# A change to a kernel

A Trainium2 kernel in raw Bass for eight cores. Each change is traced through the code before it is run; then its result is given, and at the end why.

## The inputs

From the reference program:

~~~python
kernel_name = 'mk_hybrid_d2_jaxref_r8_0025a0'
~~~

The reference program's inputs, by name, type and shape, before any split over the cores:

~~~text
L0_attn_a_x: float32 [4, 512, 128]
L0_attn_a_Wq: float32 [128, 128]
L0_attn_a_bq: float32 [128]
L0_attn_a_Wk: float32 [128, 128]
L0_attn_a_bk: float32 [128]
L0_attn_a_Wv: float32 [128, 128]
L0_attn_a_bv: float32 [128]
L0_attn_a_Wo: float32 [128, 128]
L0_attn_a_bo: float32 [128]
L0_attn_b_w_cq: float32 [128, 96]
L0_attn_b_g_qnorm: float32 [96]
L0_attn_b_w_dq_nope: float32 [96, 512]
L0_attn_b_w_dq_rope: float32 [96, 1024]
L0_attn_b_w_ckv: float32 [128, 32]
L0_attn_b_g_kvnorm: float32 [32]
L0_attn_b_w_dk_nope: float32 [32, 512]
L0_attn_b_w_dv: float32 [32, 512]
L0_attn_b_w_krope: float32 [128, 64]
L0_attn_b_w_imp: float32 [128, 1]
L0_attn_b_w_selk: float32 [128, 1536]
L0_attn_b_w_selv: float32 [128, 512]
L0_attn_b_w_wink: float32 [128, 1536]
L0_attn_b_w_winv: float32 [128, 512]
L0_attn_b_w_gate: float32 [128, 3]
L0_attn_b_w_proj: float32 [512, 128]
L0_ffn_n1_w: float32 [128]
L0_ffn_n2_w: float32 [128]
L0_ffn_wq: float32 [128, 128]
L0_ffn_wk: float32 [128, 128]
L0_ffn_wv: float32 [128, 128]
L0_ffn_wo: float32 [128, 128]
L0_ffn_qn_w: float32 [8]
L0_ffn_kn_w: float32 [8]
L0_ffn_gate_w: float32 [4, 128]
L0_ffn_e0_up: float32 [256, 128]
L0_ffn_e0_down: float32 [128, 256]
L0_ffn_e1_w1: float32 [256, 128]
L0_ffn_e1_w2: float32 [256, 128]
L0_ffn_e1_down: float32 [128, 256]
L0_ffn_e2_l1: float32 [256, 128]
L0_ffn_e2_l2: float32 [256, 256]
L0_ffn_e2_l3: float32 [256, 256]
L0_ffn_e2_l4: float32 [128, 256]
L0_ffn_e3_down: float32 [128, 128]
L0_ffn_e3_up: float32 [256, 128]
L0_ffn_e3_out: float32 [128, 256]
L1_attn_a_Wq: float32 [128, 128]
L1_attn_a_bq: float32 [128]
L1_attn_a_Wk: float32 [128, 128]
L1_attn_a_bk: float32 [128]
L1_attn_a_Wv: float32 [128, 128]
L1_attn_a_bv: float32 [128]
L1_attn_a_Wbeta: float32 [128, 128]
L1_attn_a_bbeta: float32 [128]
L1_attn_a_Walpha: float32 [128, 128]
L1_attn_a_balpha: float32 [128]
L1_attn_b_w_qkv: float32 [128, 3072]
L1_attn_b_w_gates: float32 [128, 16]
L1_attn_b_w_out: float32 [1024, 128]
L1_ffn_weight: float32 [128, 128]
L1_ffn_bias: float32 [128]
~~~

## The kernel

This version passes the check below. Parts that the changes do not touch are left out, as marked.

~~~python
from contextlib import ExitStack
import numpy as np
from concourse import mybir
F32 = mybir.dt.float32
BF16 = mybir.dt.bfloat16
ALU = mybir.AluOpType
ACT = mybir.ActivationFunctionType
AX = mybir.AxisListType
P = 128
BATCH, SEQ, D = 4, 512, 128
CORES = 8
NT = SEQ // P
# ... lines 13 to 37 left out
    at, out = 0, {}
    for name, rows, cols in table:
# ... lines 40 to 72 left out
def ln_scalar(act, m, s, tiles=NT):
# ... lines 74 to 82 left out
def linear_attention(nc, m, x, weights, tables):
# ... lines 84 to 87 left out
    with ExitStack() as ctx:
# ... lines 89 to 92 left out
        with nc.Block() as block:
# ... lines 94 to 104 left out
            def _(pe):
# ... lines 106 to 118 left out
                for t in range(NT):
                    pe.matmul(m.ps[1 + t][:, 0:384], m.YT[:, t * P:(t + 1) * P], m.w["a_wqkv"],
                              start=False, stop=True, skip_group_check=True).then_inc(s["proj"], 1)
                def turn(g):
                    for k, pad in enumerate((m.Kp, m.Qp)):
# ... lines 124 to 130 left out
                        mm.then_inc(s["turned"], 1)
                def scores(g):
                    pe.wait_ge(s["laid"], 2 * g + 2)
                    if g:
                        pe.wait_ge(s["masked"], 4 * g)
# ... lines 136 to 140 left out
                    mm.then_inc(s["scores"], 1)
# ... lines 142 to 151 left out
                def values(g):
# ... lines 153 to 159 left out
                    pe.wait_ge(s["masked"], 4 * g + 4)
# ... lines 161 to 165 left out
                    mm.then_inc(s["numden"], 1)
# ... lines 167 to 171 left out
                for g in range(NG):
# ... lines 173 to 177 left out
                    if g + 2 == NG:
                        pe.wait_ge(s["laid"], 2 * NG)
                        for t in range(NT):
                            pe.matmul(m.ps[7][:, t * P:(t + 1) * P], m.ones[0:1, 0:P],
                                      m.w["a_brow"][:, 384:512], start=(t == 0), stop=False,
                                      skip_group_check=True)
# ... lines 184 to 187 left out
            def _(act):
# ... lines 189 to 199 left out
                def lay(g):
                    act.wait_ge(s["turned"], 2 * g + 1)
                    act.copy(keys_of(g), m.ps[6][:]).then_inc(s["laid"], 1)
                    act.wait_ge(s["turned"], 2 * g + 2)
# ... lines 204 to 211 left out
            def _(dve):
# ... lines 213 to 235 left out
                def masks(g):
                    if g >= 2:
                        dve.wait_ge(s["numden"], g - 1)
# ... lines 239 to 243 left out
                    dve.wait_ge(s["scores"], g + 1)
                    for j in range(4):
                        dve.tensor_tensor(weights_of(g, j).rearrange("p (c i) -> p c i", c=NT),
                                          m.ps[j][:].rearrange("p (c i) -> p c i", c=NT),
                                          m.t["upto"].unsqueeze(1).to_broadcast([P, NT, P]),
                                          ALU.mult).then_inc(s["masked"], 1)
# ... lines 250 to 269 left out
                pool.tensor_copy(m.identb[:], m.t["ident"])
# ... lines 271 to 282 left out
def take_numden(act, m, s, g):
    act.wait_ge(s["numden"], g + 1)
    act.copy(m.Aall[:, g, :], m.ps[5][:]).then_inc(s["numden_out"], 1)
def invert(dve, m, s, g, eps=0.0):
    dve.wait_ge(s["numden_out"], g + 1)
    if g:
        dve.wait_ge(s["normed"], g)
    dve.transpose(m.R[:], m.Aall[:, g, :]).then_inc(s["den_turned"], 1)
    dve.wait_ge(s["den_turned"], g + 1)
    dens, small = m.R[:].rearrange("p (n r) -> p n r", r=32)[:, :, 8], m.g16b[:]
    if eps:
        dve.tensor_scalar(small, dens, eps, None, ALU.add).then_inc(s["den_eps"], 1)
        dve.wait_ge(s["den_eps"], g + 1)
        dens = small
    dve.reciprocal(small, dens).then_inc(s["rden"], 1)
def widen(engine, m, s, g):
    engine.wait_ge(s["rden"], g + 1)
    engine.tensor_copy(m.A[:].rearrange("p (n r) -> p n r", r=32), m.g16b[:].unsqueeze(2).to_broadcast([P, 16, 32])
                       ).then_inc(s["rden_wide"], 1)
def turn_back(dve, m, s, g):
    dve.wait_ge(s["rden_wide"], g + 1)
    dve.transpose(m.R[:], m.A[:]).then_inc(s["spread"], 1)
def scale_nums(engine, m, s, g):
    engine.wait_ge(s["spread"], g + 1)
    engine.tensor_tensor(m.Aall[:, g, :], m.Aall[:, g, :], m.R[:], ALU.mult).then_inc(s["normed"], 1)
# ... lines 308 to 314 left out
def project(pe, m, s, bank, weights, started=False):
    for g in range(NG):
        pe.wait_ge(s["normed"], g + 1)
# ... lines 318 to 326 left out
HEAD_COLS = 1280
def unit_cols(u):
    return sum(WIDTH[kt] for kt, _ in UNITS[u])
def score_max(pe, m, q, k, before, done, tiles=range(NT), places=range(NT), bank_of=lambda m, place: m.ps[place % 2]):
    for place in places:
        before(place)
        i = tiles[place]
        bank = bank_of(m, place)
        pe.matmul(bank[:, 0:(i + 1) * P], q[:, i * P:(i + 1) * P], k[:, 0:(i + 1) * P],
                  start=True, stop=False, skip_group_check=True)
        pe.matmul(bank[:, i * P:(i + 1) * P], m.identb[:], m.mask_qk[:], start=False, stop=True,
                  skip_group_check=True).then_inc(done, 1)
def score_unit(pe, m, q, k, u, bank, done):
    for n, (kt, at) in enumerate(UNITS[u]):
        pe.matmul(bank[:, at:at + WIDTH[kt]], k[:, kt * P:(kt + 1) * P], q[:, kt * P:SEQ],
                  start=(n == 0), stop=False, skip_group_check=True)
        mm = pe.matmul(bank[:, at:at + P], m.identb[:], m.mask_kq[:], start=False, stop=True,
                       skip_group_check=True)
# ... lines 345 to 347 left out
def rms_scalar_sum(act, m, s, after=None):
# ... lines 349 to 356 left out
def rms_vector(dve, m, s):
# ... lines 358 to 360 left out
    dve.reciprocal(m.rstd[:], m.std[:]).then_inc(s["sq_rstd"], 1)
# ... lines 362 to 365 left out
def rms_tensor(pe, m, s, bank):
    for t in range(NT):
        pe.wait_ge(s["h_ready"], t + 1)
        pe.transpose(m.ps[bank][:, t * P:(t + 1) * P], m.H[:, t, :], m.ident).then_inc(s["h_turned"], 1)
# ... lines 370 to 390 left out
TURNS = head_turns()
# ... lines 392 to 398 left out
def maxima_at(n):
    early = {-1: [0, 1, 2], 0: [3], 1: [4, 5]}
    return early[n] if n in early else [n + LOOK_AHEAD] if n + LOOK_AHEAD < 16 else []
def ffn_attention(nc, m):
# ... lines 403 to 410 left out
    probs = m.big[:].rearrange("p (n c) -> p n c", c=HEAD_COLS)
# ... lines 412 to 415 left out
    with ExitStack() as ctx:
# ... lines 417 to 420 left out
        with nc.Block() as block:
# ... lines 422 to 441 left out
            def _(pe):
# ... lines 443 to 448 left out
                def turn(i):
                    what, pair, _ = TURNS[i]
# ... lines 451 to 460 left out
                    mm.then_inc(s["turned"], 1)
# ... lines 462 to 475 left out
                def second(n, units):
                    wait_laid(pe, s, TURN_AT["max", n // 2])
                    for u in units:
                        if 3 * n + u >= 2:
                            pe.wait_ge(s["probs"], 3 * n + u - 1)
                        score_unit(pe, m, queries[:, n // 2, :], keys[:, n, :], u, m.ps[2 + (3 * n + u) % 2], s["scores"])
                def values(g, tiles):
                    if g:
                        pe.wait_ge(s["numden_out"], g)
                    for kt in tiles:
                        pe.wait_ge(s["probs"], 12 * g + 10 + [kt in [i for i, _ in unit] for unit in UNITS].index(True))
# ... lines 487 to 490 left out
                    if NT - 1 in tiles:
                        mm.then_inc(s["numden"], 1)
# ... lines 493 to 521 left out
            def _(act):
# ... lines 523 to 526 left out
                for half in range(2):
# ... lines 528 to 534 left out
                    act.wait_ge(s["head_mean"], half + 1)
                    act.activation(m.hstd[:, r], m.hmean[:, r], ACT.Sqrt).then_inc(s["head_std"], 1)
                warm(act, m, ACT.Exp)
                def lay(i):
                    what, pair, _ = TURNS[i]
                    act.wait_ge(s["turned"], i + 1)
# ... lines 541 to 569 left out
                for n in range(16):
                    for u in range(3):
                        act.wait_ge(s["scores"], 3 * n + u + 1)
                        act.activation(probs[:, n % 6, UNIT_AT[u]:UNIT_AT[u] + unit_cols(u)],
                                       m.ps[2 + (3 * n + u) % 2][:, 0:unit_cols(u)], ACT.Exp, scale=scale
                                       ).then_inc(s["probs"], 1)
# ... lines 576 to 585 left out
            def _(dve):
# ... lines 587 to 597 left out
                dve.reciprocal(roots, roots).then_inc(s["ln_rstd"], 1)
# ... lines 599 to 603 left out
                def head_sums(half):
# ... lines 605 to 609 left out
                    dve.wait_ge(s["head_sum"], 2 * half + 2)
                    dve.tensor_scalar(m.hmean[:, r], flat(m.hsum)[:, r], 0.125, FFN_EPS, ALU.mult, ALU.add
                                      ).then_inc(s["head_mean"], 1)
                def norm_heads(half):
                    r = slice(64 * half, 64 * half + 64)
                    dve.wait_ge(s["head_std"], half + 1)
                    dve.reciprocal(flat(m.hsum)[:, r], m.hstd[:, r]).then_inc(s["head_rstd"], 1)
                    dve.wait_ge(s["head_rstd"], half + 1)
                    for t in (2 * half, 2 * half + 1):
                        dve.wait_ge(s["vcopy"], t + 1)
                        dve.tensor_tensor(qk[:, :, t, :, :],
                                          m.ps[1 + t][:, 0:256].rearrange("p (n j d) -> p n j d", j=2, d=8),
                                          m.hsum[:, t, :].rearrange("p (n j) -> p n j", j=2).unsqueeze(3)
                                          .to_broadcast([P, 16, 2, 8]), ALU.mult).then_inc(s["normed_qk"], 1)
# ... lines 624 to 630 left out
                def split(n, part):
# ... lines 632 to 637 left out
                    dve.tensor_copy(hi_q, q.unsqueeze(2).to_broadcast([P, rows, 3, 8])).then_inc(s["hi_q"], 1)
# ... lines 639 to 667 left out
                for n in range(16):
# ... lines 669 to 672 left out
                    for i, (what, pair, after) in enumerate(TURNS):
                        if after == n and LAID[i] != "laid":
                            dve.wait_ge(s["turned"], i + 1)
# ... lines 676 to 707 left out
def experts(nc, m, quantize_weight):
    with ExitStack() as ctx:
        s, used = sems(nc, ctx, "moe", RMS_SEMS + "gate_sum logits gmax gshift gexp gsum grec probs gt "
                       "eq eqlow rank_terms rank kept topsum topeps toprec weights hidden_sum hidden gated out_sum "
                       "mixed residual chain weight_ready weight_turned weight_laid")
        with nc.Block() as block:
# ... lines 714 to 717 left out
            def _(pe):
# ... lines 719 to 723 left out
                for n, (name, sources, w, at, func) in enumerate(HIDDEN):
# ... lines 725 to 738 left out
                    while outs and outs[0][0] == n:
# ... lines 740 to 747 left out
                        for t in range(NT):
# ... lines 749 to 751 left out
                            mm = pe.matmul(m.ps[6 + done % 2][:, r], m.hid[:, TILE[b], r],
                                           m.w[w][:, P:256], start=False, stop=True,
                                           skip_group_check=True)
                        mm.then_inc(s["out_sum"], 1)
                        done += 1
                if quantize_weight:
                    pe.wait_ge(s["weight_ready"], 1)
                    pe.wait_ge(s["hidden"], len(HIDDEN))
                    pe.transpose(m.ps[0][:, 0:P], m.PT[:, 0, P:2 * P], m.ident).then_inc(s["weight_turned"], 1)
# ... lines 761 to 779 left out
            def _(dve):
# ... lines 781 to 794 left out
                dve.reciprocal(m.g4b[:], m.g4[:]).then_inc(s["grec"], 1)
                dve.wait_ge(s["grec"], 1)
                dve.tensor_tensor(te(m.g16), te(m.g16b), over(m.g4b[:]), ALU.mult
                                  ).then_inc(s["probs"], 1)
                dve.wait_ge(s["probs"], 1)
# ... lines 800 to 822 left out
                dve.reciprocal(m.g4b[:], m.g4[:]).then_inc(s["toprec"], 1)
# ... lines 824 to 888 left out
for at, item in enumerate(maxima(0)):
# ... lines 890 to 906 left out
def latent_attention(nc, m, mw):
    scale = 96 ** -0.5
    X = m.banks[:, 0:4, :]
    with ExitStack() as ctx:
# ... lines 911 to 950 left out
        with nc.Block() as block:
# ... lines 952 to 982 left out
            def _(pe):
# ... lines 984 to 986 left out
                def put(item):
# ... lines 988 to 1010 left out
                    elif kind == "before":
# ... lines 1012 to 1014 left out
                        for t in range(1, NT):
                            mm = pe.matmul(bank[:, t:4], m.ones[:], m.small[:, 20:24 - t], start=False, stop=True,
                                           skip_group_check=True)
# ... lines 1018 to 1028 left out
                    elif kind == "max":
# ... lines 1030 to 1039 left out
                        cols = (i + 1) * P
# ... lines 1041 to 1044 left out
                        mm = pe.matmul(tiles[:, :, i * P:cols], m.identb[:],
                                       m.mask_qk[:].unsqueeze(1).to_broadcast([P, len(heads), P]), start=False, stop=True,
                                       skip_group_check=True)
# ... lines 1048 to 1069 left out
                def scores(n, u, parts):
                    g, x = QUADS[n]
                    if 0 in parts:
                        if 3 * n + u:
                            pe.wait_ge(s["probs"], exps_count(n, u) - 2)
# ... lines 1075 to 1089 left out
                    if 3 in parts:
                        mm.then_inc(s["scores"], 1)
                def values(n, u, tiles, last):
# ... lines 1093 to 1097 left out
                    if n and u == 0:
                        pe.wait_ge(s["num_out"], n)
                        pe.wait_ge(s["den_out"], n)
                    v = m.V1 if x == LATENT else m.VW
                    for kt in tiles:
                        at = dict(UNITS[u])[kt]
                        for bank in (4, 5) if n == LAST else (4,):
                            for j in range(4):
                                mm = pe.matmul(m.ps[bank][32 * j:32 * j + 32, kt * P:SEQ],
                                               v[:, kt, 4 * g + j, :] if bank == 4 else m.ones[:, 0:32],
                                               m.probs[u][:, j, at:at + WIDTH[kt]], start=(kt == 0), stop=(kt == 2),
                                               skip_group_check=True)
                    if last:
                        mm.then_inc(s["read"], 1)
                def denominators(n):
                    pe.wait_ge(s["summed"], 3 * n + 3)
                    for j in range(4):
                        mm = pe.matmul(m.ps[5][32 * j:32 * j + 32, P:SEQ], m.ones[:, 0:32], m.den_sum[:, j, P:SEQ],
                                       start=True, stop=True, skip_group_check=True)
                    mm.then_inc(s["read"], 1)
# ... lines 1118 to 1122 left out
                def latents():
# ... lines 1124 to 1142 left out
                    mm.then_inc(s["turned"], 1)
# ... lines 1144 to 1184 left out
                pe.wait_ge(s["probs"], exps_count(n, 2))
                for g in range(NG):
                    pe.wait_ge(s["normed"], min(2 * g + 2, n))
# ... lines 1188 to 1193 left out
                for t in range(NT):
                    mm = pe.matmul(m.ps[0][:, t * P:(t + 1) * P], m.nums[n % 2][:, t * P:(t + 1) * P],
                                   m.w["m_proj"][:, 3 * P:4 * P], start=False, stop=True,
                                   skip_group_check=True)
                mm.then_inc(s["out_sum"], 1)
            @block.scalar
            def _(act):
# ... lines 1201 to 1253 left out
                def exponentials(n, u):
                    act.wait_ge(s["scores"], scores_count(n, u))
# ... lines 1256 to 1258 left out
                    cols = unit_cols(u)
                    for j in (0, 2):
                        act.activation(m.probs[u][:, j:j + 2, 0:cols], X[:, j:j + 2, 0:cols], ACT.Exp, scale=scale
                                       ).then_inc(s["probs"], 1)
                def take_num(n):
                    act.wait_ge(s["read"], 3 * n + 3)
                    if n >= 2:
                        act.wait_ge(s["normed"], n - 1)
                    act.copy(m.nums[n % 2], m.ps[4]).then_inc(s["num_out"], 1)
# ... lines 1268 to 1282 left out
                act.wait_ge(s["turned"], 1)
                act.activation(m.NCT, m.ps[7][:], ACT.Copy, scale=m.w["m_gqkv"]).then_inc(s["laid"], 1)
                warm(act, m, ACT.Exp)
                for item in OPENING:
                    if not by_vector(item):
                        if item == ("v1", 0):
                            act.wait_ge(s["gates"], 1)
# ... lines 1290 to 1322 left out
            def _(dve):
                def take(item):
                    kind, bank = item[0], ring(item)
                    wait_filled(dve, item)
                    if kind in ("q", "win"):
# ... lines 1328 to 1332 left out
                        done = dve.tensor_tensor(m.R2[part], bank, m.t["rope_s"], ALU.mult)
# ... lines 1334 to 1363 left out
                    elif kind == "vs":
                        done = dve.scalar_tensor_tensor(
# ... lines 1366 to 1384 left out
                def invert(n):
                    dve.wait_ge(s["read"], 3 * n + 3)
                    if n:
                        dve.wait_ge(s["spread"], n)
                    dve.transpose(m.turned, m.ps[5]).then_inc(s["den_out"], 1)
                    dve.wait_ge(s["den_out"], n + 1)
                    dens = m.turned.rearrange("p (n r) -> p n r", r=32)[:, :, 0]
                    dve.reciprocal(m.g16b[:], dens).then_inc(s["rden"], 1)
                def turn_back(n):
                    dve.wait_ge(s["rden"], n + 1)
                    dve.tensor_copy(m.turned.rearrange("p (n r) -> p n r", r=32),
                                    m.g16b[:].unsqueeze(2).to_broadcast([P, 16, 32])).then_inc(s["rden_wide"], 1)
                    dve.wait_ge(s["rden_wide"], n + 1)
                    if n >= 2:
                        dve.wait_ge(s["normed"], n - 1)
                    dve.transpose(m.dens[n % 2], m.turned).then_inc(s["spread"], 1)
                def scale_picked(g):
# ... lines 1402 to 1405 left out
                    dve.reciprocal(m.g64b[:, 0:16], sums).then_inc(s["picked_rden"], 1)
# ... lines 1407 to 1413 left out
                def squares():
                    dve.wait_ge(s["latent"], NT)
                    dve.tensor_copy(m.R[:, 0:2 * P], m.ps[3][:, 0:2 * P]).then_inc(s["copied"], 1)
# ... lines 1417 to 1428 left out
                def rope_key(half, to, table):
                    dve.wait_ge(s["krope"], half + 1)
                    dve.scalar_tensor_tensor(to, m.ps[(0, 4)[half]], 1.0 / 16, m.t[table], ALU.mult, ALU.mult
                                             ).then_inc(s["rope_parts"], 1)
                def norm_latents():
                    dve.wait_ge(s["roots"], 1)
                    dve.reciprocal(m.small[:, 56:64], m.small[:, 40:48]).then_inc(s["rroots"], 1)
# ... lines 1436 to 1440 left out
                def spread_key(half):
                    r = slice(32 * half, 32 * half + 32)
                    dve.wait_ge(s["k_ready"], half + 1)
# ... lines 1444 to 1456 left out
                def scale_gates():
# ... lines 1458 to 1460 left out
                    dve.tensor_scalar(m.gates[:], m.small[:, 52:55], m.small[:, 16:17], None, ALU.mult
                                      ).then_inc(s["gates"], 1)
# ... lines 1463 to 1539 left out
                dve.wait_ge(s["num_out"], n + 1)
                dve.wait_ge(s["spread"], n + 1)
                dve.tensor_tensor(m.nums[n % 2], m.nums[n % 2], m.dens[n % 2], ALU.mult).then_inc(s["last"], 1)
# ... lines 1543 to 1545 left out
            def _(pool):
# ... lines 1547 to 1553 left out
                def cut(n, u):
                    pool.wait_ge(s["probs"], exps_count(n, u))
# ... lines 1556 to 1559 left out
                def add(n, u):
                    pool.wait_ge(s["cut"], cuts_count(n, u))
                    for kt, at in UNITS[u]:
# ... lines 1563 to 1569 left out
                        else:
                            pool.wait_ge(s["summed"], 3 * n + (1, 0, 2, 1)[kt])
                        pool.tensor_tensor(to, before, m.probs[u][:, :, at:at + WIDTH[kt]], ALU.add).then_inc(s["summed"], 1)
                def norm(n):
                    g, x = QUADS[n]
                    num, den = m.nums[n % 2], m.dens[n % 2]
                    pool.wait_ge(s["spread"], n + 1)
                    pool.wait_ge(s["num_out"], n + 1)
                    if x == LATENT:
                        pool.tensor_tensor(m.Aall[:, g, :], num, den, ALU.mult).then_inc(s["normed"], 1)
                    else:
                        pool.tensor_tensor(num, num, den, ALU.mult).then_inc(s["part"], 1)
                        pool.wait_ge(s["part"], g + 1)
                        pool.tensor_tensor(m.Aall[:, g, :], m.Aall[:, g, :], num, ALU.add).then_inc(s["normed"], 1)
                def join(g):
                    pool.wait_ge(s["normed"], 2 * g + 1 if g else 2)
# ... lines 1586 to 1589 left out
                pool.tensor_tensor(m.KR[0], m.KR[0], m.Q[:, 4, :], ALU.subtract).then_inc(s["k_ready"], 1)
                pool.wait_ge(s["rope_parts"], 4)
                pool.tensor_tensor(m.KR[1], m.KR[1], m.Q[:, 3, :], ALU.add).then_inc(s["k_ready"], 1)
# ... lines 1593 to 1612 left out
def gated_attention(nc, m):
# ... lines 1614 to 1623 left out
    with ExitStack() as ctx:
# ... lines 1625 to 1627 left out
        with nc.Block() as block:
# ... lines 1629 to 1632 left out
            def _(pe):
# ... lines 1634 to 1642 left out
                for h in range(2):
# ... lines 1644 to 1647 left out
                    mm.then_inc(s["scores"], 1)
# ... lines 1649 to 1708 left out
            def _(dve):
# ... lines 1710 to 1772 left out
                for h in range(2):
                    dve.wait_ge(s["decay"], NT * (h + 1))
                    dve.wait_ge(s["scores"], h + 1)
# ... lines 1776 to 1790 left out
HALVES = 2
def quantize(dve, chain, done, src, dst, tmp, scales, columns, parts=1):
# ... lines 1793 to 1821 left out
def quantized_linear(nc, m, sw=None, out_row=None):
    x, tiles = (m.X, NT) if out_row is None else (m.XS, QT)
    cols, half = tiles * P, tiles * P // HALVES
    with ExitStack() as ctx:
        s, used = sems(nc, ctx, "fp6", LN_SEMS + "weights chain ready turned laid out_sum residual")
        with nc.Block() as block:
# ... lines 1828 to 1838 left out
            def _(dve):
                ln_vector(dve, m, s, x, tiles)
                dve.wait_ge(s["ln_y"], tiles)
                quantize(dve, s["chain"], s["ready"], flat(m.Y)[:, 0:cols], m.H.rearrange("p t d -> p (t d)")[:, 0:cols],
                         [m.PT[:, n, :] for n in range(4)], m.small, cols, HALVES)
                for h in range(HALVES):
                    dve.wait_ge(s["out_sum"], h + 1)
                    r = slice(h * half, (h + 1) * half)
                    dve.tensor_tensor(flat(x)[:, r], flat(x)[:, r], m.ps[1 + 2 * h][:, 0:half], ALU.add
                                      ).then_inc(s["residual"], 1)
            @block.tensor
            def _(pe):
                for h in range(HALVES):
                    for t in range(tiles // HALVES):
                        pe.matmul(m.ps[1 + 2 * h][:, t * P:(t + 1) * P], m.ones[0:1, 0:P], m.w["q_brow"],
                                  start=(t == 0), stop=False, skip_group_check=True)
                for h in range(HALVES):
                    pe.wait_ge(s["ready"], h + 1)
                    for t in range(tiles // HALVES):
                        mm = pe.transpose(m.ps[2 * h][:, t * P:(t + 1) * P], m.H[:, tiles // HALVES * h + t, :], m.ident)
                    mm.then_inc(s["turned"], 1)
                for h in range(HALVES):
                    pe.wait_ge(s["laid"], h + 1)
                    for t in range(tiles // HALVES):
                        mm = pe.matmul(m.ps[1 + 2 * h][:, t * P:(t + 1) * P], m.YT[:, h * half + t * P:h * half + (t + 1) * P],
                                       m.WQT[:], start=False, stop=True, skip_group_check=True)
                    mm.then_inc(s["out_sum"], 1)
            @block.scalar
            def _(act):
                ln_scalar(act, m, s, tiles)
                for h in range(HALVES):
                    act.wait_ge(s["turned"], h + 1)
                    act.copy(m.YT[:, h * half:(h + 1) * half], m.ps[2 * h][:, 0:half]).then_inc(s["laid"], 1)
        retire(m, ctx, used)
SOFTCAP = 50.0
QT = 2
OWN_TILES = [(0, 3), (1, 2)]
HEAD_P = 768
HP_AT = [0, 256, 512, 640]
HP_WIDTH = [256, 256, 128, 128]
CAP_UNITS = [[0, 1], [2, 3]]
CAP_BANKS = [[2, 3], [6, 7]]
PAIRS = 8
S_COLS = PAIRS * 3 * P + 4 * P + P
def own_rows_of(dve, pick, out, x, s, done):
    dve.tensor_scalar(out[:], x[:, 0:NT:3, :], pick[:, 0:1], None, ALU.mult).then_inc(s[done], 1)
    dve.wait_ge(s[done], 1)
    dve.scalar_tensor_tensor(out[:], x[:, 1:3, :], pick[:, 1:2], out[:], ALU.mult, ALU.add
                             ).then_inc(s[done], 1)
def capped_attention(nc, m):
    b = Named()
    b.w = m.hid[:, 0:6, :].rearrange("p n c -> p (n c)").rearrange("p (g c) -> p g c", g=PAIRS)
    b.q = [m.B1[:, n, :] for n in range(2)]
    b.k = [m.PT[:, n, :] for n in range(2)]
# ... lines 1893 to 1905 stand in the diff
            def _(sp):
                clear_stale(sp, m)
            @block.gpsimd
# ... lines 1909 to 1915 stand in the diff
                ln_tensor(pe, m, s, 2)
                pe.wait_ge(s["picks"], 2)
                pe.wait_ge(s["own_y"], 2)
                for t in range(QT):
                    mm = pe.transpose(m.ps[3][:, t * P:(t + 1) * P], m.YS[:, t, :], m.ident)
                mm.then_inc(s["own_turned"], 1)
                keep_warm(pe, m, m.ps[7], 2)
                def project_qk(g):
                    if g:
                        pe.wait_ge(s["v_laid"], g)
                    pe.matmul(m.ps[0][:, 0:256], b.w[:, g, 0:P], b.yst, start=True, stop=True)
                    if g:
                        pe.wait_ge(s["qk_laid"], 2 * g)
                    pe.matmul(m.ps[1][:], b.w[:, g, P:2 * P], m.YT[:], start=True, stop=True
# ... lines 1930 to 1936 left out
                def scores(g):
                    pe.wait_ge(s["qk_laid"], 2 * g + 2)
                    for u, tiles in enumerate(CAP_UNITS):
                        if g:
                            pe.wait_ge(s["tanhs"], 4 * g - 2 + 2 * u)
                        for kt in tiles:
                            at = HP_AT[kt] - HP_AT[tiles[0]]
                            for j in range(2):
                                r = slice(64 * j, 64 * j + 64)
                                mm = pe.matmul(m.ps[CAP_BANKS[u][j]][:, at:at + HP_WIDTH[kt]],
                                               b.k[g % 2][r, kt * P:(kt + 1) * P],
                                               b.q[g % 2][r, 256 - HP_WIDTH[kt]:256], start=True, stop=True)
                        mm.then_inc(s["scores"], 1)
                def values(g):
                    pe.wait_ge(s["masked"], 4 * g + 4)
                    pe.wait_ge(s["v_laid"], g + 1)
                    if g:
# ... lines 1954 to 1970 stand in the diff
                          ).then_inc(s["gate_sum"], 1)
                project_qk(0)
                project_v(0)
                pe.wait_ge(s["gates"], 1)
                scores(0)
                project_qk(1)
                project_v(1)
                for g in range(PAIRS):
                    if g + 1 < PAIRS:
                        scores(g + 1)
# ... lines 1981 to 1994 stand in the diff
                ln_scalar(act, m, s)
                ln_copy(act, m, s, 2)
                act.wait_ge(s["own_turned"], 1)
                act.copy(b.yst, m.ps[3][:, 0:256]).then_inc(s["own_yt"], 1)
# ... lines 1999 to 2019 stand in the diff
                take_num(PAIRS - 1)
            @block.vector
            def _(dve):
                ln_vector(dve, m, s)
                dve.wait_ge(s["ln_y"], NT)
                own_rows_of(dve, m.t["pick"], m.YS, m.Y, s, "own_y")
                own_rows_of(dve, m.t["pick"], m.XS, m.X, s, "own_x")
                def lay_qk(g):
                    dve.wait_ge(s["qk"], g + 1)
                    if g >= 2:
                        dve.wait_ge(s["scores"], 2 * g - 2)
                    dve.tensor_copy(b.q[g % 2], m.ps[0][:, 0:256]).then_inc(s["qk_laid"], 1)
                    dve.tensor_copy(b.k[g % 2], m.ps[1][:]).then_inc(s["qk_laid"], 1)
# ... lines 2033 to 2044 stand in the diff
                                      ).then_inc(s["masked"], 1)
                    last = p[:, HP_AT[3]:HP_AT[3] + P]
                    dve.tensor_tensor(last, last, mask[:, 3 * P:4 * P], ALU.mult).then_inc(s["masked"], 1)
                lay_qk(0)
# ... lines 2049 to 2080 stand in the diff
        retire(m, ctx, used)
def ffn(nc, m, quantize_weight=False):
    ffn_attention(nc, m)
    experts(nc, m, quantize_weight)
def batch_row(nc, m, out_row, x, weights, tables, m_weights, s_weights):
    linear_attention(nc, m, x, weights, tables)
    ffn(nc, m, quantize_weight=True)
    latent_attention(nc, m, m_weights)
    ffn(nc, m)
    gated_attention(nc, m)
    quantized_linear(nc, m, sw=s_weights)
    capped_attention(nc, m)
    quantized_linear(nc, m, out_row=out_row)
    m.stale.close()
def more_memory(sb, m, b12):
# ... lines 2096 to 2099 left out
    wide = sb("probs", [P, 3, 3, SEQ])
    m.probs_wide = wide
    cols = wide[:].rearrange("p h u c -> p (h u c)")
    m.S = cols[:, 0:768].rearrange("p (g c n) -> p g c n", g=2, c=3)
# ... lines 2104 to 2114 left out
    spread = m.Kp[:].rearrange("p t h d -> p (t h d)").bitcast(BF16).rearrange("p (j n) -> p j n", n=SEQ)
    m.KWB = sb("KWB", [P, 4, SEQ], BF16)
    m.stage, m.latent_stage = [spread[:, 0:3, :], spread[:, 3:6, :]], spread[:, 6, :]
    m.KR = [m.Q[:, 6, :], m.Q[:, 7, :]]
# ... lines 2119 to 2125 left out
    m.turned = big[:, spare + 512 * 6:spare + 512 * 7]
    m.probs = [cols[:, 0:2048].rearrange("p (j c) -> p j c", j=4), cols[:, 2048:4096].rearrange("p (j c) -> p j c", j=4),
# ... lines 2128 to 2130 left out
    m.nums, m.dens = ([own[:], big[:, spare + 512 * n:spare + 512 * n + 512]] for n, own in ((4, m.A), (5, m.R)))
# ... lines 2132 to 2134 left out
    m.small, m.own, m.gates = sb("small", [P, 64]), sb("own", [P, 20]), sb("gates", [P, 3])
    m.XS, m.YS = (m.hid[:, n, 0:QT * P].rearrange("p (t d) -> p t d", t=QT) for n in (8, 9))
    m.pick8 = m.hid[:, 10, 0:72]
    m.SELT = cols[:, 4096:4096 + P]
    m.den_sum = sb("den_sum", [P, 4, SEQ])
# ... lines 2140 to 2149 left out
        m.banks = ctx.enter_context(nc.psum_tensor("bank", [P, 8, 512], F32))
        m.ps = [m.banks[:, i, :] for i in range(8)]
# ... lines 2152 to 2155 left out
        m.ident = m.t["ident"]
# ... lines 2157 to 2163 left out
        m.Q = sb("Q", [P, 2 * NG, SEQ])
# ... lines 2165 to 2168 left out
        m.R, m.A = sb("R", [P, SEQ]), sb("A", [P, SEQ])
# ... lines 2170 to 2172 left out
def pack(table, parts):
    at, cols = offsets(table)
# ... lines 2175 to 2190 left out
def tables(place):
# ... lines 2192 to 2198 left out
    return pack(TABLES, {
        "ident": np.eye(P), "mask_qk": np.where(q > k, NEG, 0.0), "mask_kq": np.where(q < k, NEG, 0.0),
        "upto": k <= q, "before": k < q, "block": (k // 32) == (q // 32),
        "rope_c": np.tile(cos, (4, 1)), "rope_s": np.tile(sin, (4, 1)),
        "below": q < k,
        "iota": np.tile(np.arange(32), (P, 1)),
        "pick": np.tile(np.arange(2) == place, (P, 1)),
        "lower4": np.tile((e[None, :] < e[:, None]).reshape(1, 16), (P, 1)),
# ... lines 2207 to 2211 left out
def kernel(**inputs):
# ... lines 2213 to 2216 left out
    host = {name: np.ascontiguousarray(a) for name, a in host_arrays(**inputs).items()}
    x = host.pop("x")
    own = {name: host.pop(name) for name in ("tables", "s_weights")}
    cores = [dict(host, x=np.ascontiguousarray(x[c // 2]),
                  **{name: np.ascontiguousarray(a[c % 2]) for name, a in own.items()}) for c in range(CORES)]
    args = [nc.dram_tensor(name, cores[0][name].shape, F32, kind="ExternalInput").ap()
            for name in ("x", "weights", "tables", "m_weights", "s_weights")]
    args.append(nc.dram_tensor("out", (QT * P, D), F32, kind="ExternalOutput").ap())
    program(nc, *args)
    results = run_bass_kernel_spmd(nc, cores, core_ids=list(range(CORES))).results
    out = np.empty((BATCH, NT, P, D), np.float32)
    for c in range(CORES):
        out[c // 2, list(OWN_TILES[c % 2])] = results[c]["out"].reshape(QT, P, D)
    return out.reshape(BATCH, SEQ, D)
def host_arrays(**inputs):
    v = {n: np.asarray(a) for n, a in inputs.items()}
# ... lines 2233 to 2237 left out
    side = lambda *ws: np.concatenate(ws, axis=1)
    weights = pack(WEIGHTS, {
        "a_wqkv": side(a["Wq"].T, a["Wk"].T, a["Wv"].T), "a_wo": head_rows(a["Wo"].T),
        "a_brow": np.concatenate([a["bq"], a["bk"], a["bv"], a["bo"]]),
        "f_wqkv": side(f["wq"].T, f["wk"].T, f["wv"].T), "f_wo": head_rows(f["wo"].T),
        "f_n1": f["n1_w"], "f_n2": f["n2_w"], "f_qn": np.tile(f["qn_w"], (P, 1)), "f_kn": np.tile(f["kn_w"], (P, 1)),
# ... lines 2244 to 2248 left out
        "m_cq": b["w_cq"], "m_ckv": b["w_ckv"], "m_krope": np.concatenate([np.tile(half, (1, 4)) for half in np.split(b["w_krope"], 2, axis=1)], axis=1),
        "m_imp": np.tile(b["w_imp"], (1, P)), "m_gate": b["w_gate"], "m_gqkv": np.concatenate([b["g_qnorm"], b["g_kvnorm"]]),
        "m_dv": np.concatenate([np.zeros((96, 512), np.float32), b["w_dv"]]), "m_selv": b["w_selv"], "m_winv": b["w_winv"],
        "m_proj": b["w_proj"].reshape(NG, P, D).transpose(1, 0, 2),
        "g_wqk": side(g["Wq"].T, g["Wk"].T),
        "g_wkvab": side(g["Wk"].T, g["Wv"].T, g["Wbeta"].T, g["Walpha"].T),
        "g_bcol": np.stack([g["bq"], g["bk"]], axis=1),
        "g_brow": np.tile(np.concatenate([g["bk"], g["bv"], g["bbeta"], g["balpha"]]), (P, 1)),
        "s_wout": h["w_out"].reshape(8, P, D).transpose(1, 0, 2),
        "q_w": v["L1_ffn_weight"], "q_brow": v["L1_ffn_bias"],
    })
    m_weights = np.zeros((NG, P, M_COLS), np.float32)
    nope = np.concatenate([b["w_dq_rope"].reshape(96, 16, 64), b["w_dq_nope"].reshape(96, 16, 32)], axis=2)
    win, sel = rope_order(b["w_wink"], 16), rope_order(b["w_selk"], 16)
    for grp in range(NG):
        hs = slice(4 * grp, 4 * grp + 4)
        m_weights[grp, 96:P, 3 * 384:] = b["w_dk_nope"][:, 128 * grp:128 * grp + 128]
        for n, w in enumerate((nope, win, sel)):
# ... lines 2267 to 2273 stand in the diff
~~~

## The check

Each version is built for the chip and then run in the instruction-level simulator with its race detector on. The run must end, and the outputs must be finite and agree with the reference within bounds. A version can fail by a data race, a semaphore race, a deadlock, NaN or inf, wrong values, a read of memory that it has not written, or a refusal by the build. The simulator fills memory that was never written with NaN and refuses most reads of bytes that still belong to an earlier tile.

## Change 1, to the kernel above

~~~diff
--- before.py
+++ after.py
@@ -1893,13 +1893,21 @@
     b.v = [m.PT[:, 2 + n, :].rearrange("p (t c) -> p t c", t=NT) for n in range(2)]
     b.num = m.Q[:, 0:4, :].rearrange("p n c -> p (n c)").rearrange("p (g c) -> p g c", g=PAIRS)
     b.probs = m.probs_wide[:].rearrange("p h u c -> p (h u c)").rearrange("p (n c) -> p n c", c=HEAD_P)
-    b.gate, b.den, b.turned = (m.A[:, 0:256], m.A[:, 256:512], m.R[:, 0:256])
-    b.spread = [m.R[:, 256:512], m.Q[:, 4, 0:256]]
+    b.gate, b.den = m.A[:, 0:256], m.A[:, 256:512]
+    b.rden = [m.R[:, 0:256], m.R[:, 256:512]]
+    b.more = m.den_sum[:].rearrange("p j c -> p (j c)")[:, 0:2 * HEAD_P].rearrange("p (n c) -> p n c", c=HEAD_P)
     b.yst = m.Q[:, 5, 0:256]
     scale = 64 ** -0.5
+    def probs_of(g, j):
+        return b.probs[:, 2 * (g % 3) + j, :] if g % 3 < 2 else b.more[:, j, :]
+    def den_rows(g, j):
+        return 32 * (2 * j + g % 2)
+    def spread_of(g):
+        bank, at = (1, 0, 1, 0, 3, 6, 7, 0)[g], (0, 0, 256, 256, 0, 0, 0, 0)[g]
+        return m.ps[bank][:, at:at + 256]
     with ExitStack() as ctx:
         s, used = sems(nc, ctx, "cap", LN_SEMS + "picks own_x own_y own_turned own_yt gate_sum gates qk qk_laid v v_laid "
-                       "scores tanhs probs masked numden num_out den den_turned rden rden_back spread normed "
+                       "scores tanhs probs masked nums dens num_out den rden spread normed "
                        "out_sum residual")
         with nc.Block() as block:
             @block.sync
@@ -1909,7 +1917,7 @@
             def _(pool):
                 pool.memset(m.pick8, 0.0).then_inc(s["picks"], 1)
                 pool.wait_ge(s["picks"], 1)
-                pool.memset(m.pick8[:, 0:72:8], 1.0).then_inc(s["picks"], 1)
+                pool.memset(m.pick8[:, 0:72:2], 1.0).then_inc(s["picks"], 1)
             @block.tensor
             def _(pe):
                 keep_warm(pe, m, m.ps[7], 8)
@@ -1954,17 +1962,46 @@
                         pe.wait_ge(s["num_out"], g)
                     for kt in range(NT):
                         cols = slice(256 - HP_WIDTH[kt], 256)
-                        for j, what in ((0, "num"), (1, "den"), (1, "num"), (0, "den")):
-                            p = b.probs[:, 2 * (g % 2) + j, HP_AT[kt]:HP_AT[kt] + HP_WIDTH[kt]]
+                        for j in range(2):
                             r = slice(64 * j, 64 * j + 64)
-                            if what == "num":
-                                pe.matmul(m.ps[4][r, cols], b.v[g % 2][:, kt, r], p, start=(kt == 0),
-                                          stop=(kt == NT - 1), skip_group_check=True)
-                            else:
-                                mm = pe.matmul(m.ps[5][r, cols], m.pick8[:, (8 - g) % 8:(8 - g) % 8 + 64], p,
-                                               start=(kt == 0 and g == 0),
-                                               stop=(kt == NT - 1 and g == PAIRS - 1), skip_group_check=True)
-                    mm.then_inc(s["numden"], 1)
+                            mm = pe.matmul(m.ps[4][r, cols], b.v[g % 2][:, kt, r],
+                                           probs_of(g, j)[:, HP_AT[kt]:HP_AT[kt] + HP_WIDTH[kt]], start=(kt == 0),
+                                           stop=(kt == NT - 1), skip_group_check=True)
+                    mm.then_inc(s["nums"], 1)
+                def denominators(i):
+                    if i == 2:
+                        pe.wait_ge(s["den"], 1)
+                    for kt in range(NT):
+                        cols = slice(256 - HP_WIDTH[kt], 256)
+                        for g in (2 * i, 2 * i + 1):
+                            for j in range(2):
+                                at = den_rows(g, j)
+                                mm = pe.matmul(m.ps[5][at:at + 32, cols], m.pick8[:, i % 2:i % 2 + 32],
+                                               probs_of(g, j)[:, HP_AT[kt]:HP_AT[kt] + HP_WIDTH[kt]],
+                                               start=(kt == 0 and i % 2 == 0), stop=(kt == NT - 1 and i % 2 == 1),
+                                               skip_group_check=True)
+                    mm.then_inc(s["dens"], 1)
+                def spread(g):
+                    pe.wait_ge(s["rden"], g // 4 + 1)
+                    if g < 4:
+                        pe.wait_ge(s["v_laid"], PAIRS)
+                    else:
+                        pe.wait_ge(s["tanhs"], 4 * PAIRS)
+                    for j in range(2):
+                        at = den_rows(g, j)
+                        mm = pe.matmul(spread_of(g)[64 * j:64 * j + 64, :],
+                                       m.ident[at:at + 32, at + g // 2:at + g // 2 + 1].to_broadcast([32, 64]),
+                                       b.rden[g // 4][at:at + 32, :], start=True, stop=True, skip_group_check=True)
+                    mm.then_inc(s["spread"], 1)
+                def output(g):
+                    pe.wait_ge(s["normed"], g + 1)
+                    if g == 0:
+                        pe.wait_ge(s["tanhs"], 4 * PAIRS)
+                    for t in range(QT):
+                        mm = pe.matmul(m.ps[2][:, t * P:(t + 1) * P], b.num[:, g, t * P:(t + 1) * P],
+                                       m.w["s_wout"][:, g * P:(g + 1) * P], start=(g == 0 and t == 0),
+                                       stop=(g == PAIRS - 1), skip_group_check=True)
+                    return mm
                 pe.wait_ge(s["ln_yt"], 1)
                 pe.wait_ge(s["own_yt"], 1)
                 pe.matmul(m.ps[6][:, 0:256], m.hid[:, 7, 0:P], b.yst, start=True, stop=True
@@ -1981,14 +2018,19 @@
                     if g + 2 < PAIRS:
                         project_qk(g + 2)
                     values(g)
+                    if g % 2:
+                        denominators(g // 2)
                     if g + 2 < PAIRS:
                         project_v(g + 2)
-                for g in range(PAIRS):
-                    pe.wait_ge(s["normed"], g + 1)
-                    for t in range(QT):
-                        mm = pe.matmul(m.ps[2][:, t * P:(t + 1) * P], b.num[:, g, t * P:(t + 1) * P],
-                                       m.w["s_wout"][:, g * P:(g + 1) * P], start=(g == 0 and t == 0),
-                                       stop=(g == PAIRS - 1), skip_group_check=True)
+                    if g == PAIRS - 2:
+                        for early in range(4):
+                            spread(early)
+                for g in range(4):
+                    output(g)
+                for g in range(4, PAIRS):
+                    spread(g)
+                for g in range(4, PAIRS):
+                    mm = output(g)
                 mm.then_inc(s["out_sum"], 1)
             @block.scalar
             def _(act):
@@ -1999,21 +2041,22 @@
                 act.wait_ge(s["gate_sum"], 1)
                 act.activation(b.gate, m.ps[6][:, 0:256], ACT.Exp, scale=-1.0).then_inc(s["gates"], 1)
                 def take_num(g):
-                    act.wait_ge(s["numden"], g + 1)
+                    act.wait_ge(s["nums"], g + 1)
                     act.copy(b.num[:, g, :], m.ps[4][:, 0:256]).then_inc(s["num_out"], 1)
                 for g in range(PAIRS):
-                    if g >= 2:
-                        act.wait_ge(s["numden"], g - 1)
+                    if g >= 3:
+                        act.wait_ge(s["nums"], g - 2)
+                        act.wait_ge(s["dens"], (g - 3) // 2 + 1)
                     for u, tiles in enumerate(CAP_UNITS):
                         act.wait_ge(s["scores"], 2 * g + u + 1)
                         at, cols = HP_AT[tiles[0]], sum(HP_WIDTH[kt] for kt in tiles)
                         for j in range(2):
-                            act.activation(b.probs[:, 2 * (g % 2) + j, at:at + cols],
+                            act.activation(probs_of(g, j)[:, at:at + cols],
                                            m.ps[CAP_BANKS[u][j]][:, 0:cols], ACT.Tanh, scale=scale / SOFTCAP
                                            ).then_inc(s["tanhs"], 1)
                     for j in range(2):
                         act.wait_ge(s["tanhs"], 4 * g + 3 + j)
-                        p = b.probs[:, 2 * (g % 2) + j, :]
+                        p = probs_of(g, j)
                         act.activation(p, p, ACT.Exp, scale=SOFTCAP).then_inc(s["probs"], 1)
                     if g:
                         take_num(g - 1)
@@ -2033,12 +2076,12 @@
                 def lay_v(g):
                     dve.wait_ge(s["v"], g + 1)
                     if g >= 2:
-                        dve.wait_ge(s["numden"], g - 1)
+                        dve.wait_ge(s["nums"], g - 1)
                     dve.tensor_copy(b.v[g % 2].rearrange("p t c -> p (t c)"), m.ps[0][:]
                                     ).then_inc(s["v_laid"], 1)
                 def mask(n):
                     dve.wait_ge(s["probs"], n + 1)
-                    p = b.probs[:, 2 * (n // 2 % 2) + n % 2, :]
+                    p = probs_of(n // 2, n % 2)
                     three = p.rearrange("p (t c) -> p t c", c=256)[:, :, 0:P]
                     mask = m.hid[:, 6, :]
                     dve.tensor_tensor(three, three, mask[:, 0:3 * P].rearrange("p (t c) -> p t c", c=P), ALU.mult
@@ -2049,32 +2092,31 @@
                 lay_v(0)
                 lay_qk(1)
                 lay_v(1)
+                def invert_half(half):
+                    dve.wait_ge(s["dens"], 2 * half + 2)
+                    dve.wait_ge(s["gates"], 1)
+                    dve.scalar_tensor_tensor(b.den, b.gate, 1.0, m.ps[5][:, 0:256], ALU.add, ALU.mult
+                                             ).then_inc(s["den"], 1)
+                    dve.wait_ge(s["den"], half + 1)
+                    dve.reciprocal(b.rden[half], b.den).then_inc(s["rden"], 1)
+                    dve.wait_ge(s["rden"], half + 1)
+                def normalise(g):
+                    dve.wait_ge(s["spread"], g % 2 + 3 if g < 4 else g + 1)
+                    dve.wait_ge(s["num_out"], g + 1)
+                    dve.tensor_tensor(b.num[:, g, :], b.num[:, g, :], spread_of(g), ALU.mult).then_inc(s["normed"], 1)
                 for g in range(PAIRS):
                     mask(2 * g)
                     mask(2 * g + 1)
                     if g + 2 < PAIRS:
                         lay_qk(g + 2)
                         lay_v(g + 2)
-                dve.wait_ge(s["numden"], PAIRS)
-                dve.wait_ge(s["gates"], 1)
-                dve.scalar_tensor_tensor(b.den, b.gate, 1.0, m.ps[5][:, 0:256], ALU.add, ALU.mult
-                                         ).then_inc(s["den"], 1)
-                dve.wait_ge(s["den"], 1)
-                dve.transpose(b.turned, b.den).then_inc(s["den_turned"], 1)
-                dve.wait_ge(s["den_turned"], 1)
-                eight = b.turned.rearrange("p (n r) -> p n r", r=32)[:, :, 0:8]
-                dve.reciprocal(eight, eight).then_inc(s["rden"], 1)
-                dve.wait_ge(s["rden"], 1)
-                dve.transpose(b.den, b.turned).then_inc(s["rden_back"], 1)
-                dve.wait_ge(s["rden_back"], 1)
-                for g in range(PAIRS):
-                    if g >= 2:
-                        dve.wait_ge(s["normed"], g - 1)
-                    dve.stream_shuffle(b.spread[g % 2], b.den, [g] * 32).then_inc(s["spread"], 1)
-                    dve.wait_ge(s["spread"], g + 1)
-                    dve.wait_ge(s["num_out"], g + 1)
-                    dve.tensor_tensor(b.num[:, g, :], b.num[:, g, :], b.spread[g % 2], ALU.mult
-                                      ).then_inc(s["normed"], 1)
+                    if g == 4:
+                        invert_half(0)
+                for g in range(4):
+                    normalise(g)
+                invert_half(1)
+                for g in range(4, PAIRS):
+                    normalise(g)
                 dve.wait_ge(s["out_sum"], 1)
                 dve.wait_ge(s["own_x"], 2)
                 dve.tensor_tensor(flat(m.XS), flat(m.XS), m.ps[2][:, 0:256], ALU.add).then_inc(s["residual"], 1)
@@ -2267,7 +2309,7 @@
             parts = w[:, hs].reshape(w.shape[0], 4, 3, 32).transpose(0, 2, 1, 3)
             m_weights[grp, 0:w.shape[0], 384 * n:384 * n + 384] = parts.reshape(w.shape[0], 384)
     qkv = h["w_qkv"].reshape(P, 3, PAIRS, P).transpose(0, 2, 1, 3).reshape(P, PAIRS * 3 * P)
-    gate = np.tile(h["w_gates"].reshape(P, PAIRS, 2).transpose(0, 2, 1)[:, :, None, :], (1, 1, 8, 1)).reshape(P, P)
+    gate = np.tile(h["w_gates"].reshape(P, PAIRS // 2, 2, 2).transpose(0, 3, 2, 1)[:, :, :, None, :], (1, 1, 1, 8, 1)).reshape(P, P)
     s_weights = np.stack([np.concatenate([qkv, own_mask(place), gate], axis=1) for place in range(2)])
     return {"x": v["L0_attn_a_x"], "weights": weights, "tables": np.stack([tables(0), tables(1)]), "m_weights": m_weights,
             "s_weights": s_weights}
~~~

### Trace

1. The hunks in order.
 - Names: `b.turned` and `b.spread` go. `b.rden` is the two halves of `m.R`, `b.more` is 1536 columns of `m.den_sum`, and helpers `probs_of`, `den_rows`, `spread_of` appear. `numden`, `den_turned` and `rden_back` become `nums` and `dens`.
 - Pool: ones in `pick8` at step 2 instead of 8.
 - PE: `values` keeps only numerators in bank 4. New are `denominators` (bank 5), `spread` (banks 0, 1, 3, 6, 7) and `output` (bank 2).
 - PE loop: `denominators` on odd g, four spreads at g = 6, and a new tail.
 - ACT: three probability slots, waits on `nums` and `dens`.
 - DVE: `lay_v` and `mask` are renamed, `invert_half` and `normalise` replace the transposes and shuffle.
 - Host: the gate columns are reordered.

2. Denominator values. `pick8[:, i % 2:i % 2 + 32]` with ones at even columns gives ones on even output rows for even i and odd rows for odd i. Rows start at `32 * (2 * j + g % 2)`: g=0 has 0 and 64, g=1 has 32 and 96. i=0 fills even rows with pairs 0 and 1, and i=1 odd rows with pairs 2 and 3. `spread` picks row `at + g // 2`: 0,0,1,1 for the first half and 2,2,3,3 for the second. Parities match: g=4 comes from i=2 (even row 2), g=7 from i=3 (odd row 3).

3. Does one start flag destroy another's sum? `start=(kt == 0 and i % 2 == 0)` fires once per quadrant. The Trainium skill's PSUM page says such a start clears the written bits over the bank in the quadrants written, and groups in different quadrants are independent. At kt=0 the output spans columns 0 to 256, so every later matmul adds, i=1 included, which adds zero to the even rows. All 128 rows end positive, so no unused row of the reciprocal becomes infinite and spoils the 0-weighted terms of the spread.

4. Gate layout. Head is 2g+j = 4(g//2)+2(g%2)+j. The reshape to (4, 2, 2), transposed to (j, parity, g//2) with eight repeats, puts column 64j+32·parity+4·rep+g//2. Row `at + g // 2`, with rep 0, is exactly the chosen one. Unselected rows mix a den with another gate, but stay finite and meet a zero weight.

5. Spread operands. The stationary is a 32-row identity column broadcast to 64. With K=32 and M=64 the output is `rden[at + g//2]` on partitions 64j to 64j+64, which are the numerator rows of head j. Starts of 0/32/64/96 for rows and 0/64 for outputs fit the 32-grid. Could two row tiles meet in one bank and quadrant? The tensor page relates row tiles to operand starts, and the PSUM page records collisions for different row tiles on one bank × quadrant. For g=0 and 2 in bank 1, quadrants 0–1 see only row tile 0 and quadrants 2–3 only row tile 64. For g=1 and 3 in bank 0 the tiles are 32 and 96 likewise. The quoted vendor sentence is per bank, while the measured error is per quadrant; disjoint quadrants leave a small doubt only.

6. Bank reuse in the first spreads. They need `rden` 1 and `v_laid` 8. `lay_v(7)` is the last reader of bank 0, `lay_qk(7)` of bank 1, and `scores(7)` already waited for `qk_laid` 16 on PE. No later projection exists, since `g + 2 < PAIRS` ends at 7. `normalise` waits for `g % 2 + 3`: bank 1 is read after spread 2 finished (count 3), bank 0 after spread 3 (count 4). So no DVE read overlaps a write to its bank.

7. Late spreads. Banks 3, 6 and 7 are score banks; `tanhs` 32 shows every ACT read done. Bank 0 takes spread 7 after `rden` 2, issued on DVE after `normalise(3)`; PE also passed `normed` 4 in `output(3)`. `output(0)` waits for `tanhs` 32 before bank 2, and its single start clears the bank before both t slices are written. `spread(2)` starting in bank 1 clears bits only, leaving the spread 0 data readable.

8. Probability slots. The slot of g=3 was g=0, read through `denominators(0)`: ACT waits `nums` 1 and `dens` 1. g=4 needs pair 1, also `dens` 1. g=5 needs pair 2: (5-3)//2+1 = 2. g=6 needs pair 3: 2. g=7 needs pair 4: 3, from `denominators(2)`. Every reuse follows its last reader. `denominators` itself follows `values(2i+1)`, which waited `masked` 4(2i+1)+4, thus both pairs are masked. `b.more` is 2×768 = 1536 of the 2048 columns of `den_sum`, written by tanh before exp, mask and matmul read it. Other uses of `den_sum` printed lie in latent attention. Whether left-out lines use it cannot be told from the lines shown.

9. Deadlock, first trips. PE g=1: `values(1)` needs `masked` 8 and `num_out` 1, from `take_num(0)` after exps of g=1. Then `denominators(0)` has no wait and frees ACT g=3.
 Middle: PE g=3 gives `dens` 2 once `values(3)` has `num_out` 3, from ACT g=3. ACT g=5 waits for that, while nothing before it on PE needs ACT g=5. DVE at g=4 takes `mask(8)`, `mask(9)`, `lay_qk(6)` and `lay_v(6)`, whose `project_v(6)` follows `values(4)`, needing `masked` 20 from those masks. `invert_half(0)` then has `dens` 2 long since.
 PE g=5: `denominators(2)` waits `den` 1, given on DVE at g=4. It yields `dens` 3 for ACT g=7.

10. Last trips. PE g=6: `scores(7)` needs `tanhs` 28 from ACT g=6, `values(6)` needs `num_out` 6, then the four spreads need `v_laid` 8 from DVE g=5. PE g=7: `values(7)` needs `masked` 32; DVE reaches it without waiting for the spreads. `denominators(3)` gives `dens` 4. `normalise(0..3)`, `invert_half(1)`, rden 2, spreads 4–7, `normalise(4..7)` and `output(4..7)` chain forward with no cycle; the final `mm` carries `out_sum`.

11. Bank 5 and SBUF hazards. `denominators(2)` waits `den` 1, after the DVE read of bank 5; the second read waits `dens` 4. `b.den` is overwritten after `wait_ge(s["rden"], half + 1)` of the first half. The two `rden` halves are disjoint. Each DVE instruction has one PSUM tensor operand. `take_num` uses `nums`, and `values` still waits `num_out` before bank 4 is rewritten. Each new semaphore has one producing engine.

12. Forecast: the riskiest new access is the spread into banks 0 and 1 while DVE still has projections to lay and later reads them; `pe.wait_ge(s["v_laid"], PAIRS)` and the `g % 2 + 3` wait close it. Values, slots and order all check, leaving only the row-tile reading and left-out lines as doubt. A pass is expected.

Verdict before the run: it passes the check (chance of passing: 86 in 100).

### Result

The version passed the check. It also gave the right result on a Trainium2 chip.

## Why change 1 passed

A near version failed with a data race:

~~~text
PsumBankConflict: PSUM bank conflict (core 0): PE WRITE(bank) and the earlier PE WRITE(bank) both use PSUM bank 1, partitions 0-31, and nothing orders them: the earlier instruction is PE instruction #2733 and engine PE is only synchronized with PE instructions through #2716. PSUM collision: two Tensor Engine matmuls from different row tiles (stationary operands at SBUF partitions 0 and 32, tiling mode 32x64) write the same PSUM bank quadrant (partitions 0-63 and 0-63) without ordering. The PE array runs different row tiles of one tiling mode concurrently; on trn2 this is NRT error 1004 (PSUM_COLLISION) at 4 or more fp32 columns per matmul and silently wrong sums at 1-2 columns.
[cut]
~~~

From that version to this one:

~~~diff
--- before.py
+++ after.py
@@ -1904,6 +1904,6 @@
         return 32 * (2 * j + g % 2)
     def spread_of(g):
-        bank = ((1, 0), (3, 6))[g // 4][g % 4 // 2]
-        return m.ps[bank][:, 256 * (g % 2):256 * (g % 2) + 256]
+        bank, at = (1, 0, 1, 0, 3, 6, 7, 0)[g], (0, 0, 256, 256, 0, 0, 0, 0)[g]
+        return m.ps[bank][:, at:at + 256]
     with ExitStack() as ctx:
         s, used = sems(nc, ctx, "cap", LN_SEMS + "picks own_x own_y own_turned own_yt gate_sum gates qk qk_laid v v_laid "
@@ -2102,5 +2102,5 @@
                     dve.wait_ge(s["rden"], half + 1)
                 def normalise(g):
-                    dve.wait_ge(s["spread"], g + 1)
+                    dve.wait_ge(s["spread"], g % 2 + 3 if g < 4 else g + 1)
                     dve.wait_ge(s["num_out"], g + 1)
                     dve.tensor_tensor(b.num[:, g, :], b.num[:, g, :], spread_of(g), ALU.mult).then_inc(s["normed"], 1)
~~~

The spread matmuls contract over 32 partitions that start at `den_rows(g, j)`: 0 and 64 for even g, 32 and 96 for odd g. Even and odd pairs therefore run on different row tiles, and within each half the waits in `spread` (on `rden`, and on `v_laid` or `tanhs`) do not order one spread after the one before it. The layout could most easily have broken there.

The line that keeps it right is `bank, at = (1, 0, 1, 0, 3, 6, 7, 0)[g], (0, 0, 256, 256, 0, 0, 0, 0)[g]`. Bank 1 gets g = 0 and 2, bank 0 gets g = 1 and 3, so within each output quadrant one bank sees one row tile. g = 4 to 6 have banks 3, 6 and 7 alone. g = 7 returns to bank 0, whose earlier spreads g = 1 and 3 used the same row tiles, 32 and 96.

The near version's expression put g = 0 and 1 both in bank 1. Its message names that bank, partitions 0-31, and stationary operands at partitions 0 and 32, which are the output and operand starts of the j = 0 matmuls of spreads 0 and 1. The deciding rule is in the message and in the skill's PSUM page.

With a bank holding g and g + 2, `g % 2 + 3 if g < 4 else g + 1` makes DVE read it only after the second of them.

The trace in hindsight. The forecast was right. Step 5 decided it: it asked whether two row tiles could meet in one bank and quadrant, and found g = 0 and 2 in another bank than g = 1 and 3. Step 6 recounts correctly: counts 3 and 4 cover spreads 2 and 3. Step 5 left g = 4 to 7 unexamined; banks 3, 6, 7 and 0 give no mixed row tile.

Step 11's "Each new semaphore has one producing engine" holds: PE raises `nums`, `dens` and `spread`, and DVE raises `den`, `rden` and `normed`. Step 8 rested on left-out lines for other uses of `den_sum`. The simulator pass settles that doubt for the checked run, and the chip's right result supports the per-quadrant reading that step 5 left slightly open.

To carry over. When small-K matmuls with stationary operands at different start partitions are added without waits that order them, list for each PSUM bank and quadrant which row tiles write it, and check that readers wait for the last matmul in that bank.
